# Rescheduled vector-engine work in the V phase, layer-norm moments spread over two steps, and a split of the final token tile's FFN tail

A Trainium2 kernel in raw Bass, reviewed for correctness before it was run.

## The reference

~~~python
import numpy as np
import jax
import jax.numpy as jnp
def _softmax(x, axis=-1):
    return jax.nn.softmax(x, axis=axis)
def _gelu(x):
    return jax.nn.gelu(x, approximate=True)
def _silu(x):
    return jax.nn.silu(x)
def _sigmoid(x):
    return jax.nn.sigmoid(x)
def _layernorm(x, axis=-1, eps=1e-05):
    m = jnp.mean(x, axis=axis, keepdims=True)
    v = jnp.var(x, axis=axis, keepdims=True)
    return (x - m) / jnp.sqrt(v + eps)
def _scatter_add(tgt, idx, src, axis=0):
    return tgt.at[idx].add(src)
def _segment_sum(src, seg, n):
    return jax.ops.segment_sum(src, seg, n)
kernel_name = 'mk_flamingo_gated_d1_seqx_r8_361fb1'
def setup_inputs(seed: int=0):
    np.random.seed(seed)
    _w = jnp.asarray
    def _rec_inputs():
        import jax
        import jax.numpy as jnp
        _rk = jax.random.key(seed)
        x = 7.22e-05 + 1 * jax.random.normal(jax.random.fold_in(_rk, 1), (8, 128, 512), jnp.float32)
        _lenS = 128 - jax.random.randint(jax.random.fold_in(_rk, 7), (8,), 0, max(1, 128 // 4) + 1, jnp.int32)
        _lenS2 = 128 - jax.random.randint(jax.random.fold_in(_rk, 8), (8,), 0, max(1, 128 // 4) + 1, jnp.int32)
        _ctx_4096P = jax.random.normal(jax.random.fold_in(_rk, 11), (8, 16, 512), jnp.float32)
        _ctx_4096c = jax.random.dirichlet(jax.random.fold_in(_rk, 511), 0.3 * jnp.ones((16,), jnp.float32), (8, 128))
        _ctx_4096t = jnp.einsum('bsk,bkd->bsd', _ctx_4096c, _ctx_4096P)
        _ctx_4096t = _ctx_4096t * jax.lax.rsqrt(jnp.mean(jnp.square(_ctx_4096t)) + 1e-12) * 0.953939
        ctx_4096 = 4.13588e-05 + 0.999923 * (_ctx_4096t + 0.3 * jax.random.normal(jax.random.fold_in(_rk, 611), (8, 128, 512), jnp.float32))
        _validS = jnp.arange(128)[None, :] < _lenS[:, None]
        _validS2 = jnp.arange(128)[None, :] < _lenS2[:, None]
        _causal = jnp.tril(jnp.ones((128, 128), dtype=bool))
        mask_BxSxS2_bk0 = jnp.logical_not(jnp.broadcast_to(_validS2[:, None, :], (8, 128, 128)))
        _g = jax.random.normal(jax.random.fold_in(_rk, 9001), (2, 1), jnp.float32)
        _g = jnp.sign(_g) * jnp.maximum(jnp.abs(_g), 1.0) + (_g == 0) * 1.0
        g_xattn = _g[0]
        g_ffn = _g[1]
        return (x, ctx_4096, mask_BxSxS2_bk0, g_xattn, g_ffn)
    x, ctx_4096, mask_BxSxS2_bk0, g_xattn, g_ffn = _rec_inputs()
    def _L0_xattn_setup():
        import jax, jax.numpy as jnp
        import numpy as np
        B, LQ, LK, D, H, DH = (2, 128, 128, 512, 32, 128)
        EPS = 1e-05
        def _rmsnorm(x, weight):
            var = jnp.mean(jnp.square(x), axis=-1, keepdims=True)
            return x * jax.lax.rsqrt(var + EPS) * weight
        key = jax.random.key(seed)
        ks = jax.random.split(key, 8)
        scale = 0.02
        return {'hidden_states': jax.random.normal(ks[0], (B, LQ, D), jnp.float32), 'key_value_states': jax.random.normal(ks[1], (B, LK, D), jnp.float32), 'attention_mask': jax.random.randint(ks[2], (B, LQ, LK), 0, 2) > 0, 'position_bias': jax.random.normal(ks[3], (H, LQ, LK), jnp.float32), 'ln_weight': jnp.ones((D,), jnp.float32), 'w_q': jax.random.normal(ks[4], (H * DH, D), jnp.float32) * scale, 'w_k': jax.random.normal(ks[5], (H * DH, D), jnp.float32) * scale, 'w_v': jax.random.normal(ks[6], (H * DH, D), jnp.float32) * scale, 'w_out': jax.random.normal(ks[7], (D, H * DH), jnp.float32) * scale}
    _L0_xattn_all = _L0_xattn_setup()
    _L0_xattn_in = {k: v for k, v in _L0_xattn_all.items() if k in ('position_bias', 'ln_weight', 'w_q', 'w_k', 'w_v', 'w_out')}
    del _L0_xattn_all
    def _L0_ffn_setup():
        import jax, jax.numpy as jnp
        import numpy as np
        R = 16
        NUM_EXPERTS = 8
        TOP_K = 2
        LORA_ALPHA = 32
        SCALING = LORA_ALPHA / R
        key = jax.random.key(seed)
        ks = jax.random.split(key, 6)
        d_in, d_out = (512, 512)
        x = jax.random.normal(ks[0], (4, 256, d_in), dtype=jnp.float32)
        W_base = jax.random.normal(ks[1], (d_out, d_in), dtype=jnp.float32) * 0.02
        b_base = jax.random.normal(ks[2], (d_out,), dtype=jnp.float32) * 0.02
        W_router = jax.random.normal(ks[3], (NUM_EXPERTS, d_in), dtype=jnp.float32) * 0.01
        A = jax.random.normal(ks[4], (NUM_EXPERTS, R, d_in), dtype=jnp.float32) * 0.02
        B = jax.random.normal(ks[5], (NUM_EXPERTS, d_out, R), dtype=jnp.float32) * 0.02
        return {'x': x, 'W_base': W_base, 'b_base': b_base, 'W_router': W_router, 'A': A, 'B': B}
    _L0_ffn_all = _L0_ffn_setup()
    _L0_ffn_in = {k: v for k, v in _L0_ffn_all.items() if k in ('W_base', 'b_base', 'W_router', 'A', 'B')}
    del _L0_ffn_all
    return {'x': x, 'ctx_4096': ctx_4096, 'mask_BxSxS2_bk0': mask_BxSxS2_bk0, 'g_xattn': g_xattn, 'g_ffn': g_ffn, 'L0_xattn_position_bias': _L0_xattn_in['position_bias'], 'L0_xattn_ln_weight': _L0_xattn_in['ln_weight'], 'L0_xattn_w_q': _L0_xattn_in['w_q'], 'L0_xattn_w_k': _L0_xattn_in['w_k'], 'L0_xattn_w_v': _L0_xattn_in['w_v'], 'L0_xattn_w_out': _L0_xattn_in['w_out'], 'L0_ffn_W_base': _L0_ffn_in['W_base'], 'L0_ffn_b_base': _L0_ffn_in['b_base'], 'L0_ffn_W_router': _L0_ffn_in['W_router'], 'L0_ffn_A': _L0_ffn_in['A'], 'L0_ffn_B': _L0_ffn_in['B']}
def reference(x, ctx_4096, mask_BxSxS2_bk0, g_xattn, g_ffn, L0_xattn_position_bias, L0_xattn_ln_weight, L0_xattn_w_q, L0_xattn_w_k, L0_xattn_w_v, L0_xattn_w_out, L0_ffn_W_base, L0_ffn_b_base, L0_ffn_W_router, L0_ffn_A, L0_ffn_B):
    import jax
    import jax.numpy as jnp
    def _L0_xattn_ref(hidden_states, key_value_states, attention_mask, position_bias, ln_weight, w_q, w_k, w_v, w_out):
        import jax, jax.numpy as jnp
        import numpy as np
        B, LQ, LK, D, H, DH = (2, 128, 128, 512, 32, 128)
        EPS = 1e-05
        def _rmsnorm(x, weight):
            var = jnp.mean(jnp.square(x), axis=-1, keepdims=True)
            return x * jax.lax.rsqrt(var + EPS) * weight
        x = _rmsnorm(hidden_states, ln_weight)
        b, lq, _ = x.shape
        lk = key_value_states.shape[1]
        h_q = (x @ w_q.T).reshape(b, lq, H, DH)
        h_k = (key_value_states @ w_k.T).reshape(b, lk, H, DH)
        h_v = (key_value_states @ w_v.T).reshape(b, lk, H, DH)
        score = jnp.einsum('bqhd,bkhd->bhqk', h_q, h_k)
        score = score + position_bias[None]
        m = attention_mask[:, None]
        score = jnp.where(m, score, -jnp.inf)
        score = jax.nn.softmax(score, axis=-1)
        score = jnp.where(m, score, 0.0)
        attn = jnp.einsum('bhqk,bkhd->bqhd', score, h_v).reshape(b, lq, H * DH)
        out = attn @ w_out.T
        return hidden_states + out
    def _L0_ffn_ref(x, W_base, b_base, W_router, A, B):
        import jax, jax.numpy as jnp
        import numpy as np
        R = 16
        NUM_EXPERTS = 8
        TOP_K = 2
        LORA_ALPHA = 32
        SCALING = LORA_ALPHA / R
        orig_shape = x.shape
        d_in = x.shape[-1]
        x_flat = x.reshape(-1, d_in)
        logits = x_flat @ W_router.T
        probs = jax.nn.softmax(logits, axis=-1)
        topk_probs, topk_idx = jax.lax.top_k(probs, TOP_K)
        topk_probs = topk_probs / jnp.sum(topk_probs, axis=-1, keepdims=True)
        onehot = jax.nn.one_hot(topk_idx, NUM_EXPERTS, dtype=x.dtype)
        combine = jnp.einsum('nk,nke->ne', topk_probs, onehot)
        h = jnp.einsum('nd,erd->ner', x_flat, A)
        hw = h * combine[:, :, None]
        expert_out = jnp.einsum('ner,eor->no', hw, B) * SCALING
        base_out = x_flat @ W_base.T + b_base
        out = base_out + expert_out
        return out.reshape(*orig_shape[:-1], W_base.shape[0])
    x = x + jnp.tanh(g_xattn[0]) * _L0_xattn_ref(_layernorm(x, axis=-1), ctx_4096, mask_BxSxS2_bk0, L0_xattn_position_bias, L0_xattn_ln_weight, L0_xattn_w_q, L0_xattn_w_k, L0_xattn_w_v, L0_xattn_w_out)
    x = x + jnp.tanh(g_ffn[0]) * _L0_ffn_ref(_layernorm(x, axis=-1), L0_ffn_W_base, L0_ffn_b_base, L0_ffn_W_router, L0_ffn_A, L0_ffn_B)
    return x
_drawn_inputs = setup_inputs
def setup_inputs(seed=0):
    import zlib
    import numpy as np
    out = dict(_drawn_inputs(seed))
    spreads = {'L0_xattn_ln_weight': (1.0, 0.538)}
    factors = {'L0_ffn_b_base': 5.633}
    for name, (base, spread) in spreads.items():
        noise = np.random.default_rng([zlib.crc32(name.encode()), seed]).standard_normal(out[name].shape)
        drawn = base * np.exp(spread * noise) if base else spread * noise
        out[name] = jnp.asarray(drawn.astype(out[name].dtype))
    for name, factor in factors.items():
        out[name] = (out[name] * factor).astype(out[name].dtype)
    return out
~~~

## The kernel before

This version passed the check below.

Parts that the change does not touch are left out, as marked.

~~~python
from contextlib import ExitStack
import concourse.bass as bass
from concourse import mybir
F32 = mybir.dt.float32
F32R = mybir.dt.float32r
BF16 = mybir.dt.bfloat16
U8 = mybir.dt.uint8
U32 = mybir.dt.uint32
ALU = mybir.AluOpType
ACT = mybir.ActivationFunctionType
AX = mybir.AxisListType
P = 128
B = 8
D = 512
DC = D // P
H = 32
HALF = B // 2
W = HALF * P
PAIRS = H // 2
STEPS = 4 * PAIRS
E = 8
R = 16
ER = E * R
LW = ER + E
EPS = 1e-5
SCALING = 32 / R
MASKED = 1e30
WARM_UP = 30
M1, M2, M3, M4, M5, M6, M7 = range(7)
VORD = (M1, M2, M5, M6, M7, M3, M4)
UORD = (M1, M2, M6, M5, M7, M3, M4)
NP = 7
GROUPS = 4
HT = ((0, 0), (1, 1), (0, 1), (1, 0))
STEP_OF = {ht: j for j, ht in enumerate(HT)}
SLOT_PRODUCTS = ((2, 2), (1, 2), (2, 2), (1, 2))
WRING = 4
VRING = 2
OORD = (M1, M5, M6, M3, M7, M2, M4)
DUOS = PAIRS // 2
UNITS = NP * DUOS
ORING = 4
T_AT = {m: n for n, m in enumerate(OORD)}
S_AT = {M6: 0, M7: 1, M3: 2, M5: 3, M1: 4, M2: 5, M4: 6}
T_SUMS = ((1, 0, 3), (1, 1, 5), (2, 1, 6), (2, 0, 7), (3, 1, 7), (4, 0, 8), (3, 0, 9), (4, 1, 10))
EARLY_SPLITS = {(PAIRS - 2, 1): (0,), (PAIRS - 2, 2): (1,), (PAIRS - 2, 3): (2, 3), (PAIRS - 1, 0): (4,), (PAIRS - 1, 1): (5, 6),
                (PAIRS - 1, 2): (7, 8), (PAIRS - 1, 3): (9,)}
EARLY_LOADS = {(PAIRS - 2, 0): (0, 1), (PAIRS - 2, 1): (2, 3, 4), (PAIRS - 2, 2): (5,), (PAIRS - 2, 3): (6,), (PAIRS - 1, 0): (7, 8),
               (PAIRS - 1, 1): (9, 10), (PAIRS - 1, 2): (11, 12), (PAIRS - 1, 3): (13,)}
FIRST_SPLIT = 10
FIRST_LOAD = 14
X2_AT = (18, 20, 22, 24, 28, 30, 32, 34)
BB_AT = 26
LORA_AT = 36
BASE_AT = (38, 40, 42, 44)
UP_AT = 46
ORDER = (4, 5, 6, 7, 0, 1, 2, 3)
LAST_HALVES = (slice(0, D // 2), slice(D // 2, D))
ROUTE_SHIFTED = 4
ROUTE_STEPS = 22
X_SPLITS = {(2, 1): (0,), (2, 2): (1,), (2, 3): (2,), (2, 4): (3,), (2, 5): (4,), (2, 6): (5,), (3, 0): (6,)}
def flamingo_block(nc, x, ctx_t, mask, gates, bias, ln_w, w_qk, w_v, w_o, w_base, w_lora, w_up, b_base, out):
    v_dram = nc.dram_tensor("v_spill", (PAIRS, 2, 2, P, HALF, P), F32, kind="Internal").ap()
    t_dram = nc.dram_tensor("t_spill", (NP, DUOS, P, 2, W), F32, kind="Internal").ap()
    s_dram = nc.dram_tensor("s_spill", (NP, DUOS, P, 2, 2 * P), F32, kind="Internal").ap()
    stack = ExitStack()
    with stack:
        def sb(name, shape, dt=F32, on=stack):
            return on.enter_context(nc.sbuf_tensor(name, shape, dt))
        def sem(name):
            return stack.enter_context(nc.semaphore(name))
# ... lines 72 to 168 left out
        bank = [stack.enter_context(nc.psum_tensor(f"bank{n}", [P, W], F32)) for n in range(8)]
# ... lines 170 to 182 left out
        xt_ok, xb_hi_ok, xb_lo_ok = sem("xt_ok"), sem("xb_hi_ok"), sem("xb_lo_ok")
        bn_ok, mv_ok, scales_ok, xr_ok, xr_used, xf_ok = [sem(n) for n in ("bn_ok", "mv_ok", "scales_ok", "xr_ok", "xr_used", "xf_ok")]
        allowed_ok, mneg_ok, tanh_ok, gs_ok = sem("allowed_ok"), sem("mneg_ok"), sem("tanh_ok"), sem("gs_ok")
        wv_in = [[sem(f"wv_in{r}{c}") for c in range(2)] for r in range(2)]
# ... lines 187 to 203 left out
        x2_in = [sem(f"x2_in{t}") for t in range(B)]
        base_in = [sem(f"base_in{c}") for c in range(DC)]
        acc_ok, x1_ok, bn1_ok, mv1_ok, rstd1_ok, x1n_ok, x1b_ok = [
            sem(n) for n in ("acc_ok", "x1_ok", "bn1_ok", "mv1_ok", "rstd1_ok", "x1n_ok", "x1b_ok")]
        ffn_hi_ok, ffn_lo_ok, bg_ok = sem("ffn_hi_ok"), sem("ffn_lo_ok"), sem("bg_ok")
        x1t_ps, x1t_hi_ok, x1t_lo_ok = sem("x1t_ps"), sem("x1t_hi_ok"), sem("x1t_lo_ok")
        lora_ps, low_ok, route, lexp_ok, hw_ok = [sem(n) for n in ("lora_ps", "low_ok", "route", "lexp_ok", "hw_ok")]
        hwt_ps, hwt_hi_ok, hwt_lo_ok, y_ps, y_ok = [sem(n) for n in ("hwt_ps", "hwt_hi_ok", "hwt_lo_ok", "y_ps", "y_ok")]
        stored = sem("stored")
        ctx_raw = tok[:, :].rearrange("p (h c n) -> p h c n", h=2, c=DC)
        x_f = tok[:, :].rearrange("p (c n) -> p c n", c=DC)
        tt = [xs[:, 0:2, :], xs[:, 2:4, :]]
        def ctx_q(c, n):
# ... lines 217 to 219 left out
        def token_source(quarter, m):
            return {M1: quarter(0, 0), M2: quarter(1, 0), M3: quarter(1, 1), M4: tt[1], M5: tt[0], M6: tt[1], M7: tt[0]}[m]
        def x_of(t):
            return x_raw[t // HALF][:, t % HALF, :]
        def by_chunk(weights):
# ... lines 225 to 241 left out
        def cols(k):
            return slice(P * k, P * k + P)
        def v_evac(g, m, t):
            at = {M1: 0, M5: 1, M6: 2, M4: 3, M2: 0, M7: 1, M3: 2}[m]
# ... lines 246 to 249 left out
        def unit_of(p, m):
            return NP * p + UORD.index(m)
        def three_passes(pe, dst, pairs, first=True, last=True):
            n, total = 0, 3 * len(pairs)
            for (l_hi, l_lo), (r_hi, r_lo) in pairs:
                for a, b in ((l_hi, r_hi), (l_hi, r_lo), (l_lo, r_hi)):
                    mm = pe.matmul(dst, a, b, start=first and n == 0, stop=last and n == total - 1, skip_group_check=True)
                    n += 1
            return mm
        STAGE_ORDER = (M2, M7, M3, M4)
# ... lines 260 to 265 left out
        QUARTER = {M2: (0, 0), M7: (1, 1), M3: (0, 1), M4: (1, 0)}
# ... lines 267 to 275 left out
        QSTEP = {m: STEP_OF[QUARTER[m]] for m in QUARTER}
        block = stack.enter_context(nc.Block())
        @block.sync
        def _(sp):
            def load_wv(g, r, c):
                own = w_v[4 * g + 2 * r:4 * g + 2 * r + 2, :, W * c:W * c + W]
                sp.dma_start(raw_v[:, r, c, :, :], own.rearrange("k p n -> p k n")).then_inc(wv_in[r][c], 16)
            def load_ctx(c, n):
                sp.dma_start(ctx_q(c, n), ctx_t[n, :, 2 * c:2 * c + 2, :]).then_inc(ctx_in[c, n], 16)
# ... lines 285 to 314 left out
            def load_v(s):
                h, n = HT[s % 4]
                sp.dma_start(v_sb[:, s % VRING, :, :], v_dram[s // 4, h, n, :, :, :]).then_inc(v_in[s % VRING], 16)
            for g in range(GROUPS):
                more = g + 1 < GROUPS
                store_v(g, M2)
                if more:
# ... lines 322 to 341 left out
            for t in range(HALF):
                sp.wait_ge(v_stored[t], 16 * 4 * GROUPS)
            for s in range(VRING):
                load_v(s)
# ... lines 346 to 348 left out
            def load_piece(r):
# ... lines 350 to 355 left out
                for k in range(2):
                    own = w_o[2 * u + k, :, D * h:D * h + D].rearrange("p (i c n) -> p i c n", i=2, c=2)
                    sp.dma_start(s_piece[:, k, :, :], own[:, :, c, :]).then_inc(piece_in, 16)
            def store_piece(r):
                u, h, c = r // 4, r // 2 % 2, r % 2
# ... lines 361 to 416 left out
            for p in range(PAIRS):
# ... lines 418 to 420 left out
                for j in range(4):
# ... lines 422 to 427 left out
                    if s % 2 == 0:
                        store_piece(s // 2)
                    elif s + 1 < STEPS:
                        load_piece((s + 1) // 2)
                    if j == 2 and p + 2 < PAIRS:
# ... lines 433 to 459 left out
            for t in range(B - 1):
                sp.wait_ge(y_ok, t + 1)
                sp.dma_start(out[:, ORDER[t], :], acc[:, t, :]).then_inc(stored, 16)
            for n, own in enumerate(LAST_HALVES):
                sp.wait_ge(y_ok, B + n)
                sp.dma_start(out[:, ORDER[B - 1], own], acc[:, B - 1, own]).then_inc(stored, 16)
            sp.wait_ge(stored, 16 * (B + 1))
        @block.gpsimd
        def _(pool):
            pool.memset(ident[:, :], 0.0).then_inc(ident_zero, 1)
            pool.wait_ge(ident_zero, 1)
            pool.affine_select(out=ident[:, :], in_=ident[:, :], compare_op=ALU.not_equal, fill=1.0,
                               base=0, pattern=[[-1, P]], channel_multiplier=1).then_inc(ident_ok, 1)
            for e in range(E):
                pool.memset(expert[:, e:e + 1], float(e)).then_inc(consts_ok, 1)
# ... lines 475 to 493 left out
            def rms_scales(h):
                own = slice(HALF * h, HALF * h + HALF)
                pool.wait_ge(mv_ok, HALF * h + HALF)
                mean, var = mv[:, own, 0], mv[:, own, 1]
                link(pool.tensor_scalar(scales[:, 0, own], var, EPS, 0.0, ALU.add, ALU.add))
                link(pool.tensor_scalar(scales[:, 1, own], scales[:, 0, own], EPS, 0.0, ALU.mult, ALU.add))
                link(pool.tensor_tensor(scales[:, 1, own], scales[:, 1, own], var, ALU.add))
                link(pool.tensor_tensor(scales[:, :, own], scales[:, :, own], half_pow[:, :, :], ALU.pow))
                link(pool.tensor_tensor(shift[:, own], mean, scales[:, 1, own], ALU.mult))
                pool.tensor_scalar(shift[:, own], shift[:, own], -1.0, 0.0, ALU.mult, ALU.add).then_inc(scales_ok, 1)
            pool.wait_ge(ctx_in[1, 1], 16)
            pool.wait_ge(wv_lo_ok, VORD.index(M5) + 1)
# ... lines 506 to 518 left out
            pool.tensor_scalar(gated[:, 0, :], gated[:, 0, :], -1.0, 1.0, ALU.mult, ALU.add).then_inc(gs_ok, 1)
            pool.wait_ge(xf_ok, 2 * DC)
            pool.wait_ge(xr_used, B)
            token_sum(1, x_q, xt_ok, xb_lo_ok)
# ... lines 523 to 563 left out
            def s_sums(r):
# ... lines 565 to 571 left out
                pool.tensor_tensor(a12, a12, a11, ALU.subtract).then_inc(piece_ok, 1)
            pool.wait_ge(wv_lo_ok, NP * GROUPS)
            mask_step(0)
            mask_step(1)
# ... lines 576 to 583 left out
            def rstd1(g):
                own = slice(2 * g, 2 * g + 2)
                pool.wait_ge(mv1_ok, 2 * g + 2)
                link(pool.tensor_scalar(scales[:, 0, own], mv[:, own, 1], EPS, 0.0, ALU.add, ALU.add))
                pool.tensor_tensor(scales[:, 0, own], scales[:, 0, own], half_pow[:, 0, 0:2], ALU.pow).then_inc(rstd1_ok, 1)
            def add_bias(g):
                for t in (2 * g, 2 * g + 1):
# ... lines 591 to 597 left out
        def _(act):
# ... lines 599 to 643 left out
            def transposed_tokens(h):
                act.wait_ge(xr_used, HALF * h + HALF)
                if h == 0:
                    act.wait_ge(ct_ok, 4)
                for c in range(DC):
                    act.activation(x_f[:, c, W * h:W * h + W], ps_vd[c][:, :], ACT.Copy, scale=lnw[:, c:c + 1]).then_inc(xf_ok, 1)
            def wq_hi(u):
# ... lines 651 to 656 left out
                if u < 2:
                    act.wait_ge(v_prod, HALF * (NP * GROUPS - 1))
                elif u < WRING:
                    act.wait_ge(v_prod, HALF * NP * GROUPS)
                else:
                    act.wait_ge(prod, 2 * (u - WRING + 1))
                act.activation(wq[:, u % WRING, 0, :, :], wq_source(p, m), ACT.Copy).then_inc(wq_hi_ok, 1)
            for c, b_in, a_in, hi_b, hi_a in ((0, b11_in, a11_in, early_hi_ok, early_hi_ok),
# ... lines 665 to 668 left out
                act.activation(first_split(0, c), first_wv(c), ACT.Copy).then_inc(hi_a, 1)
            for v in range(NP * GROUPS):
                g, i = divmod(v, NP)
                if g == 0 and i + 1 < NP:
                    token_hi(i + 1, ctx_q, cb, ct_ok, cb_hi_ok, ctx_in)
                if v + 1 < NP * GROUPS:
                    wv_hi(v + 1)
                if v == NP * GROUPS - 1:
                    wq_hi(0)
                    wq_hi(1)
# ... lines 679 to 781 left out
            def tokens1_hi(t):
                act.wait_ge(x1t_ps, t + 1)
                act.activation(x1_hi[:, t % HALF, :, :], ps_x1[t][:, :], ACT.Copy).then_inc(x1t_hi_ok, 1)
            def router_exp(g):
                act.wait_ge(route, ROUTE_STEPS * g + ROUTE_SHIFTED)
                act.activation(lg[:, :, :], lg[:, :, :], ACT.Exp).then_inc(lexp_ok, 1)
            def hwt_hi(g):
                act.wait_ge(hwt_ps, g + 1)
                if g:
                    act.wait_ge(y_ps, 2 * g)
                act.activation(hwt[:, :, 0, :], ps_lora[g][0][:, 0:2 * P], ACT.Copy).then_inc(hwt_hi_ok, 1)
            def low_part(g):
                act.wait_ge(lora_ps, g + 1)
# ... lines 795 to 807 left out
            def ffn_hi(n):
# ... lines 809 to 816 left out
                if n - 2 in BASE_AT:
                    c = BASE_AT.index(n - 2)
                    act.wait_ge(base_in[c], 16)
                    act.activation(base_hi[:, c, :], raw_base[:, c, :], ACT.Copy).then_inc(ffn_hi_ok, 1)
                if n - 2 == UP_AT:
                    act.wait_ge(up_in, 16)
                    act.activation(up_hi[:, :], raw_up[:, :], ACT.Copy).then_inc(ffn_hi_ok, 1)
            act.wait_ge(gs_ok, 1)
            for n in range(FIRST_SPLIT, 50):
# ... lines 826 to 857 left out
        def _(ve):
            def lo(dst, src, hi):
                return ve.tensor_tensor(dst, src, hi.bitcast(F32), ALU.subtract)
            def moments(batches, source, bn_sem, mv_sem):
                for t in batches:
                    ve.bn_stats(stats[:, t, :], source(t)).then_inc(bn_sem, 1)
# ... lines 864 to 870 left out
            def first_sums():
                ve.wait_ge(ctx_in[0, 1], 16)
                ve.tensor_tensor(tt[0], ctx_q(0, 1), ctx_q(0, 0), ALU.subtract).then_inc(ct_ok, 1)
                v_sums(1, (0,))
                wv_sum(0, 1)
            def wv_sum(g, n):
# ... lines 877 to 897 left out
            def wv_lo(v):
                ve.wait_ge(wv_hi_ok, v + 1)
                lo(by_pair(wv[:, v % 2, 1, :, :]), by_chunk(wv_source(VORD[v % NP])), by_pair(wv[:, v % 2, 0, :, :])).then_inc(wv_lo_ok, 1)
            def v_sums(v, tokens=range(HALF)):
                g, i = divmod(v, NP)
                m = VORD[i]
# ... lines 904 to 910 left out
                    if m == M2:
                        ve.wait_ge(va_ok, v_evac(g, M1, t))
                        ve.tensor_tensor(dst, ps_vd[t][:, :], v_tmp[:, 0, t, :], ALU.add).then_inc(vd_ok, 1)
                    if m == M7:
                        ve.wait_ge(va_ok, v_evac(g, M5, t))
                        ve.tensor_tensor(dst, ps_va[t][:, :], v_tmp[:, 0, t, :], ALU.add).then_inc(vd_ok, 1)
                    if m == M3:
                        ve.wait_ge(va_ok, v_evac(g, M6, t))
                        ve.tensor_tensor(dst, ps_vd[t][:, :], v_tmp[:, 1, t, :], ALU.add).then_inc(vd_ok, 1)
            for c, hi_b, hi_a, n, lo_b, lo_a in ((0, early_hi_ok, early_hi_ok, 1, early_lo_ok, early_lo_ok),
                                                 (1, cb_hi_ok, wv_hi_ok, 0, cb_lo_ok, wv_lo_ok)):
                ve.wait_ge(hi_b, 1)
                lo(cb[M1][:, 1, c, :], ctx_raw[:, 0, c, :], cb[M1][:, 0, c, :]).then_inc(lo_b, 1)
                ve.wait_ge(hi_a, 1 + n)
                lo(first_split(1, c), first_wv(c), first_split(0, c)).then_inc(lo_a, 1)
            for v in range(NP * GROUPS):
                g, i = divmod(v, NP)
                if g == 0 and i + 1 < NP:
                    token_lo(i + 1, ctx_q, cb, cb_hi_ok, cb_lo_ok)
                if v + 1 < NP * GROUPS:
                    wv_lo(v + 1)
                if g == 0 and i in (2, 3):
                    if i == 2:
                        ve.wait_ge(ctx_in[1, 1], 16)
                        ve.wait_ge(ct_ok, 2)
                        ve.wait_ge(cb_lo_ok, VORD.index(M5) + 1)
                        ve.tensor_tensor(tt[0], ctx_q(1, 1), ctx_q(0, 1), ALU.subtract).then_inc(ct_ok, 1)
                    wv_sum(0, i + 1)
                if v == 0:
                    first_sums()
                if i < 2 and g:
                    wv_sum(g, i + 1)
                if v == 1:
                    v_sums(v, (1, 2, 3))
                    wv_sum(0, 2)
                else:
                    v_sums(v)
                if i in (1, 2) and g:
                    wv_sum(g, i + 2)
                if (g, i) == (0, NP - 1):
                    ve.wait_ge(x_in[0], 16)
                    moments(range(0, HALF), x_of, bn_ok, mv_ok)
                if (g, i) == (1, 1):
                    ve.wait_ge(x_in[1], 16)
                    moments(range(HALF, B), x_of, bn_ok, mv_ok)
                if (g, i) == (1, 0):
                    ve.wait_ge(mask_in, 16)
                    ve.tensor_reduce(allowed[:, :], mask8[:, :, :], AX.X, ALU.max).then_inc(allowed_ok, 1)
                for n in X_SPLITS.get((g, i), ()):
                    token_lo(n, x_q, xb, xb_hi_ok, xb_lo_ok)
            ve.wait_ge(allowed_ok, 1)
            def wq_sum(p, n):
                if n == 1:
                    ve.wait_ge(wq_in[p % 2][1], 16 * (p // 2) + 16)
                    if p:
                        ve.wait_ge(wq_lo_ok, unit_of(p - 1, M5) + 1)
                    ve.tensor_tensor(sq[:, 0, :, :], raw_q(p, 1, 0), raw_q(p, 1, 1), ALU.add).then_inc(sq_ok, 1)
                if n == 2:
                    ve.wait_ge(wq_in[p % 2][0], 16 * (p // 2) + 16)
                    ve.wait_ge(sq_ok, 4 * p + 1)
                    if p:
                        ve.wait_ge(wq_lo_ok, unit_of(p - 1, M3) + 1)
                    ve.tensor_tensor(sq[:, 1, :, :], sq[:, 0, :, :], raw_q(p, 0, 0), ALU.subtract).then_inc(sq_ok, 1)
                if n == 3:
                    if p:
                        ve.wait_ge(wq_lo_ok, unit_of(p - 1, M7) + 1)
                    ve.tensor_tensor(sq[:, 2, :, :], raw_q(p, 0, 0), raw_q(p, 1, 0), ALU.subtract).then_inc(sq_ok, 1)
                if n == 4:
                    ve.wait_ge(sq_ok, 4 * p + 2)
                    ve.wait_ge(wq_lo_ok, unit_of(p, M6) + 1)
                    ve.tensor_tensor(sq[:, 1, :, :], raw_q(p, 0, 1), sq[:, 1, :, :], ALU.subtract).then_inc(sq_ok, 1)
            def wq_lo(u):
                p, i = divmod(u, NP)
                ve.wait_ge(wq_hi_ok, u + 1)
                lo(wq[:, u % WRING, 1, :, :], wq_source(p, UORD[i]), wq[:, u % WRING, 0, :, :]).then_inc(wq_lo_ok, 1)
# ... lines 986 to 1014 left out
            def probabilities(s):
# ... lines 1016 to 1020 left out
                ve.wait_ge(inv_ok, 2 * s + 2)
                own = pr[:, s % 2, :].rearrange("p (b k) -> p b k", b=HALF)
                ve.tensor_tensor(own, own, rinv[:, :].unsqueeze(2).to_broadcast([P, HALF, P]), ALU.mult).then_inc(pr_ok, 1)
            def o_lo(n):
                ve.wait_ge(o_hi_ok, 2 * n + 1)
# ... lines 1026 to 1062 left out
            def o_sum(i):
# ... lines 1064 to 1067 left out
                for k in range(2):
                    own = ct[:, rows + k, W * half:W * half + W]
                    ve.tensor_tensor(own, (ps_oa if m == M7 else ps_oe)[k][:, :], own, ALU.add).then_inc(od_ok, 1)
            def add_output(t):
                ve.wait_ge(o_ps, t + 1)
                ve.wait_ge(acc_ok, t + 1)
                ve.scalar_tensor_tensor(acc[:, t, :], ps_x1[t][:, :], tg[:, 0:1], acc[:, t, :], ALU.mult, ALU.add).then_inc(x1_ok, 1)
                ve.wait_ge(x1_ok, t + 1)
                moments((t,), lambda t: acc[:, t, :], bn1_ok, mv1_ok)
            def center(t):
                ve.wait_ge(rstd1_ok, t // 2 + 1)
# ... lines 1079 to 1082 left out
            def tokens1_lo(t):
                ve.wait_ge(x1t_hi_ok, t + 1)
                lo(x1_lo[:, t % HALF, :, :], ps_x1[t][:, :].rearrange("p (c n) -> p c n", c=DC),
                   x1_hi[:, t % HALF, :, :]).then_inc(x1t_lo_ok, 1)
            steps = [0]
# ... lines 1088 to 1104 left out
                    link(ve.tensor_tensor(low[:, k, 0:ER], ps_lora[g][k][:, 0:ER], low[:, k, 0:ER], ALU.add), wait=False)
                ve.wait_ge(lexp_ok, g + 1)
                link(ve.tensor_reduce(lsum[:, :], lg[:, :, :], AX.X, ALU.add))
                link(ve.reciprocal(linv[:, :], lsum[:, :]))
                link(ve.tensor_tensor(lg[:, :, :], lg[:, :, :], spread(linv[:, :], E), ALU.mult))
                for k in range(2):
                    link(ve.max(top[:, k, :], lg[:, k, :]), wait=k == 1)
                for k in range(2):
                    link(ve.max_index(top_i[:, k, :], top[:, k, :], lg[:, k, :]), wait=k == 1)
                link(ve.tensor_copy(top_f[:, :, :], top_i[:, :, 0:2]), wait=False)
                link(ve.tensor_tensor(lsum[:, :], top[:, :, 0], top[:, :, 1], ALU.add))
                link(ve.reciprocal(linv[:, :], lsum[:, :]))
                link(ve.scalar_tensor_tensor(tw[:, :, :], top[:, :, 0:2], SCALING, spread(linv[:, :], 2), ALU.mult, ALU.mult))
                numbers = expert[:, :].unsqueeze(1).to_broadcast([P, 2, E])
                for n in range(2):
                    link(ve.tensor_tensor(hot[:, n, :, :], numbers, spread(top_f[:, :, n], E), ALU.is_equal), wait=n == 1)
                for n in range(2):
                    link(ve.tensor_tensor(hot[:, n, :, :], hot[:, n, :, :], spread(tw[:, :, n], E), ALU.mult), wait=n == 1)
                link(ve.tensor_tensor(comb[:, :, :], hot[:, 0, :, :], hot[:, 1, :, :], ALU.add))
                assert steps[0] == ROUTE_STEPS * (g + 1)
                if g:
                    ve.wait_ge(hwt_ps, g)
                weight = comb[:, :, :].unsqueeze(3).to_broadcast([P, 2, E, R])
                ve.tensor_tensor(hw[:, :, :].rearrange("p b (e r) -> p b e r", e=E),
                                 low[:, :, 0:ER].rearrange("p b (e r) -> p b e r", e=E), weight, ALU.mult).then_inc(hw_ok, 1)
            def hwt_lo(g):
                ve.wait_ge(hwt_hi_ok, g + 1)
                lo(hwt[:, :, 1, :], ps_lora[g][0][:, 0:2 * P].rearrange("p (b n) -> p b n", b=2), hwt[:, :, 0, :]).then_inc(hwt_lo_ok, 1)
            def finish(t):
                ve.wait_ge(x1b_ok, t + 1)
                ve.wait_ge(y_ps, t + 1)
                for own in LAST_HALVES if t == B - 1 else (slice(0, D),):
                    ve.scalar_tensor_tensor(acc[:, t, own], ps_x1[t][:, own], tg[:, 1:2], acc[:, t, own],
                                            ALU.mult, ALU.add).then_inc(y_ok, 1)
            def ffn_lo(n):
                if n - 2 == BB_AT:
                    ve.wait_ge(bb_in, 16)
                    ve.tensor_scalar(bb[:, :], bb[:, :], tg[:, 1:2], None, ALU.mult).then_inc(bg_ok, 1)
                if n - 2 == LORA_AT:
                    ve.wait_ge(ffn_hi_ok, 1)
                    lo(lora_hl[:, :, 1, :], raw_lora[:, :, :], lora_hl[:, :, 0, :]).then_inc(ffn_lo_ok, 1)
                if n - 2 in BASE_AT:
                    c = BASE_AT.index(n - 2)
                    ve.wait_ge(ffn_hi_ok, c + 2)
                    lo(base_lo[:, c, :], raw_base[:, c, :], base_hi[:, c, :]).then_inc(ffn_lo_ok, 1)
                if n - 2 == UP_AT:
                    ve.wait_ge(ffn_hi_ok, DC + 2)
                    lo(up_lo[:, :], raw_up[:, :], up_hi[:, :]).then_inc(ffn_lo_ok, 1)
            ve.wait_ge(consts_ok, E + 1)
            for n in range(FIRST_SPLIT, 44):
                o_lo(n)
                ffn_lo(n)
                if n == 4 * DUOS + 2:
                    o_sum(3)
                if n == 5 * DUOS + 2:
                    o_sum(4)
            add_output(0)
            o_lo(44)
            ffn_lo(44)
            o_lo(45)
            add_output(1)
            o_lo(46)
# ... lines 1167 to 1217 left out
        def _(pe):
# ... lines 1219 to 1221 left out
            def first_product():
                for c, b_ok, a_ok, n in ((0, early_lo_ok, early_lo_ok, 2), (1, cb_lo_ok, wv_lo_ok, 1)):
                    pe.wait_ge(b_ok, n)
                    pe.wait_ge(a_ok, n)
                    for t in range(HALF):
                        mm = three_passes(pe, ps_va[t][:, :], [((cb[M1][:, 0, c, cols(t)], cb[M1][:, 1, c, cols(t)]),
                                                                (wv[:, 0, 0, c, :], wv[:, 0, 1, c, :]))],
                                          first=c == 0, last=c == 1)
                        if c == 1:
                            mm.then_inc(v_prod, 1)
            def v_product(v, tokens=range(HALF)):
# ... lines 1233 to 1237 left out
                for t in tokens:
                    if m == M1 and g:
                        pe.wait_ge(va_ok, v_evac(g - 1, M4, t))
                    if m == M2 and g:
                        pe.wait_ge(vd_ok, v_evac(g - 1, M3, t))
                        if g == 2:
                            pe.wait_ge(xf_ok, DC + t + 1)
                    if m == M5:
                        pe.wait_ge(vd_ok, v_evac(g, M2, t))
# ... lines 1247 to 1254 left out
                    dst = (ps_vd if m in (M2, M5, M3) else ps_va)[t]
                    three_passes(pe, dst[:, :], [((cb[m][:, 0, c, cols(t)], cb[m][:, 1, c, cols(t)]),
                                                  (wv[:, v % 2, 0, c, :], wv[:, v % 2, 1, c, :])) for c in range(2)],
                                 first=m in (M1, M2, M5)).then_inc(v_prod, 1)
            def token_transposes(h):
                if h == 0:
                    pe.wait_ge(vd_ok, v_evac(1, M3, HALF - 1))
                for n in range(HALF):
                    pe.wait_ge(xr_ok, HALF * h + n + 1)
                    for c in range(DC):
                        if h and n == 0:
                            pe.wait_ge(xf_ok, c + 1)
                        last = pe.transpose(ps_vd[c][:, cols(n)], (xs, xs1)[h][:, n, cols(c)], ident[:, :])
                    last.then_inc(xr_used, 1)
            first_product()
            for v in range(1, NP * GROUPS):
                if v == 2 * NP - 1:
                    v_product(v, (0,))
# ... lines 1273 to 1277 left out
            def product(n):
# ... lines 1279 to 1284 left out
                if m == M1:
# ... lines 1286 to 1289 left out
                    else:
                        pe.wait_ge(vd_ok, 12 * GROUPS)
                if m == M2:
                    if p:
                        pe.wait_ge(ed_ok, evac(p - 1, M3, w))
                    else:
                        pe.wait_ge(va_ok, 16 * GROUPS)
                if m == M6:
                    pe.wait_ge(ea_ok, evac(p, M1, w))
# ... lines 1299 to 1307 left out
                slot = u % WRING
                three_passes(pe, dst[:, :], [((wq[:, slot, 0, w, cols(c)], wq[:, slot, 1, w, cols(c)]),
                                              (tokens[:, 0, c, :], tokens[:, 1, c, :])) for c in range(2)],
                             first=m in (M1, M2, M5)).then_inc(prod, 1)
            def scores(s):
                p, j = s // 4, s % 4
# ... lines 1314 to 1337 left out
            def output(n):
# ... lines 1339 to 1353 left out
                for h in range(2):
                    for k in range(2):
                        mm = three_passes(pe, banks[k][:, :], [((wo[:, 0, h, cols(k)], wo[:, 1, h, cols(k)]),
                                                                (at[:, 0, h, :], at[:, 1, h, :]))],
                                          first=m in (M1, M5, M2) and u == 0 and h == 0)
                mm.then_inc(o_unit, 1)
            for n in range(2 * NP):
# ... lines 1361 to 1383 left out
            def out_transposes(t):
# ... lines 1385 to 1390 left out
                    pe.wait_ge(oa_ok, 8)
                if t in (6, 7):
                    pe.wait_ge(y_ok, t - 5)
                for c in range(DC):
                    last = pe.transpose(ps_x1[t][:, cols(c)], ct[:, c, cols(ORDER[t])], ident[:, :])
                last.then_inc(o_ps, 1)
            def x1_transposes(t):
                pe.wait_ge(x1n_ok, t + 1)
                for c in range(DC):
                    last = pe.transpose(ps_x1[t][:, cols(c)], xn[:, t % 2, cols(c)], ident[:, :])
                last.then_inc(x1t_ps, 1)
            def tokens1(t):
                return [(x1_hi[:, t % HALF, c, :], x1_lo[:, t % HALF, c, :]) for c in range(DC)]
            def lora(g):
                pe.wait_ge(ffn_lo_ok, 1)
                if g == 0:
                    pe.wait_ge(pt_ok, STEPS)
                    pe.wait_ge(od_ok, 6)
                elif g < 3:
                    pe.wait_ge(hwt_lo_ok, g)
                else:
                    pe.wait_ge(y_ok, HALF)
                for t in (2 * g, 2 * g + 1):
                    pe.wait_ge(x1t_lo_ok, t + 1)
                    own = ps_lora[g][t % 2]
                    for c, (x_hi, x_lo) in enumerate(tokens1(t)):
                        pe.matmul(own[:, 0:2 * LW], x_hi, lora_hl[:, c, :, :].rearrange("p w n -> p (w n)"), start=c == 0, stop=False,
                                  skip_group_check=True)
                        mm = pe.matmul(own[:, 0:LW], x_lo, lora_hl[:, c, 0, :], start=False, stop=c == DC - 1, skip_group_check=True)
                mm.then_inc(lora_ps, 1)
            def base(t, chunks=range(DC)):
                pe.wait_ge(ffn_lo_ok, 1 + DC)
                pe.wait_ge(x1t_lo_ok, t + 1)
                three_passes(pe, ps_x1[t][:, :], [(tokens1(t)[c], (base_hi[:, c, :], base_lo[:, c, :])) for c in chunks],
                             first=0 in chunks, last=False)
            def hw_transposes(g):
                pe.wait_ge(hw_ok, g + 1)
                for k in range(2):
                    last = pe.transpose(ps_lora[g][0][:, cols(k)], hw[:, k, :], ident[:, :])
                last.then_inc(hwt_ps, 1)
            def up(t):
                pe.wait_ge(ffn_lo_ok, 2 + DC)
                pe.wait_ge(hwt_lo_ok, t // 2 + 1)
                three_passes(pe, ps_x1[t][:, :], [((hwt[:, t % 2, 0, :], hwt[:, t % 2, 1, :]), (up_hi[:, :], up_lo[:, :]))],
                             first=False).then_inc(y_ps, 1)
            for n in range(DUOS, 41):
                output(n)
            out_transposes(0)
            output(41)
            output(42)
            out_transposes(1)
            out_transposes(2)
            output(43)
            output(44)
            output(45)
            x1_transposes(0)
            output(46)
            output(47)
            x1_transposes(1)
            output(48)
            out_transposes(3)
            output(49)
            lora(0)
            output(50)
            x1_transposes(2)
            output(51)
            x1_transposes(3)
            output(52)
            hw_transposes(0)
            output(53)
            lora(1)
            output(54)
            output(55)
            base(0)
            out_transposes(4)
            up(0)
            out_transposes(5)
            hw_transposes(1)
            base(1)
            up(1)
            out_transposes(6)
            base(2)
            out_transposes(7)
            x1_transposes(4)
            up(2)
            x1_transposes(5)
            base(3)
            up(3)
            x1_transposes(6)
            x1_transposes(7)
            lora(2)
            lora(3)
            base(4)
            base(5)
            hw_transposes(2)
            base(6)
            base(7, (0, 1))
            hw_transposes(3)
            up(4)
            up(5)
            base(7, (2, 3))
            up(6)
            up(7)
def _layouts(x, ctx_4096, mask_BxSxS2_bk0, g_xattn, g_ffn, L0_xattn_position_bias, L0_xattn_ln_weight,
             L0_xattn_w_q, L0_xattn_w_k, L0_xattn_w_v, L0_xattn_w_out, L0_ffn_W_base, L0_ffn_b_base,
             L0_ffn_W_router, L0_ffn_A, L0_ffn_B):
    import numpy as np
    a = np.asarray
    def chunks(w, n):
        w = a(w)
        return w.reshape(-1, n, DC, P).transpose(0, 3, 2, 1).reshape(-1, P, DC * n)
    lora_in = np.concatenate([a(L0_ffn_A).reshape(ER, D), a(L0_ffn_W_router)], axis=0)
    return {
        "x": a(x).transpose(1, 0, 2),
        "ctx_t": a(ctx_4096).reshape(2, W, DC, P).transpose(0, 3, 2, 1),
        "mask": a(mask_BxSxS2_bk0).transpose(1, 0, 2),
        "gates": np.broadcast_to(np.concatenate([a(g_xattn), a(g_ffn)]), (P, 2)),
        "bias": a(L0_xattn_position_bias).reshape(PAIRS, 2, P, P).transpose(0, 2, 1, 3),
        "ln_w": a(L0_xattn_ln_weight).reshape(DC, P).T,
        "w_qk": np.concatenate([chunks(L0_xattn_w_q, P), chunks(L0_xattn_w_k, P)], axis=2),
        "w_v": chunks(L0_xattn_w_v, 2 * P),
        "w_o": a(L0_xattn_w_out).reshape(D, PAIRS, 2, P).transpose(1, 3, 2, 0).reshape(PAIRS, P, 2 * D),
        "w_base": chunks(L0_ffn_W_base, D)[0],
        "w_lora": chunks(lora_in, ER + E)[0],
        "w_up": a(L0_ffn_B).transpose(0, 2, 1).reshape(ER, D),
        "b_base": np.broadcast_to(a(L0_ffn_b_base), (P, D)),
    }
def kernel(**inputs):
    import numpy as np
    import concourse.bacc as bacc
    from concourse.bass_utils import run_bass_kernel_spmd
    nc = bacc.Bacc("TRN2", target_bir_lowering=False, num_devices=1)
    arrays, args = {}, {}
    for name, array in _layouts(**inputs).items():
        array = np.ascontiguousarray(array)
        arrays[f"in_{name}"] = array
        args[name] = nc.dram_tensor(f"in_{name}", array.shape, mybir.dt.from_np(array.dtype), kind="ExternalInput").ap()
    args["out"] = nc.dram_tensor("out_y", (P, B, D), F32, kind="ExternalOutput").ap()
# ... lines 1529 to 1532 left out
~~~

## The change

The change removes stalls at three points of a hand-synchronised kernel. In the last V group, the M2 sums of tokens 0 and 1 go ahead of a weight sum, so their banks are released sooner. The second half of the layer-norm moments is spread over two V steps instead of one. At the end, the last tile's remaining base chunks and LoRA up-projection run in two column halves, each with its own `y_ps` count, so the vector engine can finish the first half while the tensor engine computes the second.

~~~diff
--- before.py
+++ after.py
@@ -937,11 +937,15 @@
                         ve.tensor_tensor(tt[0], ctx_q(1, 1), ctx_q(0, 1), ALU.subtract).then_inc(ct_ok, 1)
                     wv_sum(0, i + 1)
                 if v == 0:
                     first_sums()
+                if (g, i) == (GROUPS - 1, 1):
+                    v_sums(v, (0, 1))
                 if i < 2 and g:
                     wv_sum(g, i + 1)
-                if v == 1:
+                if (g, i) == (GROUPS - 1, 1):
+                    v_sums(v, (2, 3))
+                elif v == 1:
                     v_sums(v, (1, 2, 3))
                     wv_sum(0, 2)
                 else:
                     v_sums(v)
@@ -949,11 +953,12 @@
                     wv_sum(g, i + 2)
                 if (g, i) == (0, NP - 1):
                     ve.wait_ge(x_in[0], 16)
                     moments(range(0, HALF), x_of, bn_ok, mv_ok)
-                if (g, i) == (1, 1):
+                if (g, i) in ((1, 1), (1, 2)):
                     ve.wait_ge(x_in[1], 16)
-                    moments(range(HALF, B), x_of, bn_ok, mv_ok)
+                    first = HALF if i == 1 else HALF + 2
+                    moments(range(first, first + 2), x_of, bn_ok, mv_ok)
                 if (g, i) == (1, 0):
                     ve.wait_ge(mask_in, 16)
                     ve.tensor_reduce(allowed[:, :], mask8[:, :, :], AX.X, ALU.max).then_inc(allowed_ok, 1)
                 for n in X_SPLITS.get((g, i), ()):
@@ -1131,10 +1136,10 @@
                 ve.wait_ge(hwt_hi_ok, g + 1)
                 lo(hwt[:, :, 1, :], ps_lora[g][0][:, 0:2 * P].rearrange("p (b n) -> p b n", b=2), hwt[:, :, 0, :]).then_inc(hwt_lo_ok, 1)
             def finish(t):
                 ve.wait_ge(x1b_ok, t + 1)
-                ve.wait_ge(y_ps, t + 1)
-                for own in LAST_HALVES if t == B - 1 else (slice(0, D),):
+                for n, own in enumerate(LAST_HALVES if t == B - 1 else (slice(0, D),)):
+                    ve.wait_ge(y_ps, t + 1 + n)
                     ve.scalar_tensor_tensor(acc[:, t, own], ps_x1[t][:, own], tg[:, 1:2], acc[:, t, own],
                                             ALU.mult, ALU.add).then_inc(y_ok, 1)
             def ffn_lo(n):
                 if n - 2 == BB_AT:
@@ -1417,22 +1422,22 @@
                         pe.matmul(own[:, 0:2 * LW], x_hi, lora_hl[:, c, :, :].rearrange("p w n -> p (w n)"), start=c == 0, stop=False,
                                   skip_group_check=True)
                         mm = pe.matmul(own[:, 0:LW], x_lo, lora_hl[:, c, 0, :], start=False, stop=c == DC - 1, skip_group_check=True)
                 mm.then_inc(lora_ps, 1)
-            def base(t, chunks=range(DC)):
+            def base(t, chunks=range(DC), own=slice(0, D)):
                 pe.wait_ge(ffn_lo_ok, 1 + DC)
                 pe.wait_ge(x1t_lo_ok, t + 1)
-                three_passes(pe, ps_x1[t][:, :], [(tokens1(t)[c], (base_hi[:, c, :], base_lo[:, c, :])) for c in chunks],
+                three_passes(pe, ps_x1[t][:, own], [(tokens1(t)[c], (base_hi[:, c, own], base_lo[:, c, own])) for c in chunks],
                              first=0 in chunks, last=False)
             def hw_transposes(g):
                 pe.wait_ge(hw_ok, g + 1)
                 for k in range(2):
                     last = pe.transpose(ps_lora[g][0][:, cols(k)], hw[:, k, :], ident[:, :])
                 last.then_inc(hwt_ps, 1)
-            def up(t):
+            def up(t, own=slice(0, D)):
                 pe.wait_ge(ffn_lo_ok, 2 + DC)
                 pe.wait_ge(hwt_lo_ok, t // 2 + 1)
-                three_passes(pe, ps_x1[t][:, :], [((hwt[:, t % 2, 0, :], hwt[:, t % 2, 1, :]), (up_hi[:, :], up_lo[:, :]))],
+                three_passes(pe, ps_x1[t][:, own], [((hwt[:, t % 2, 0, :], hwt[:, t % 2, 1, :]), (up_hi[:, own], up_lo[:, own]))],
                              first=False).then_inc(y_ps, 1)
             for n in range(DUOS, 41):
                 output(n)
             out_transposes(0)
@@ -1487,11 +1492,12 @@
             base(7, (0, 1))
             hw_transposes(3)
             up(4)
             up(5)
-            base(7, (2, 3))
             up(6)
-            up(7)
+            for own in LAST_HALVES:
+                base(7, (2, 3), own)
+                up(7, own)
 def _layouts(x, ctx_4096, mask_BxSxS2_bk0, g_xattn, g_ffn, L0_xattn_position_bias, L0_xattn_ln_weight,
              L0_xattn_w_q, L0_xattn_w_k, L0_xattn_w_v, L0_xattn_w_out, L0_ffn_W_base, L0_ffn_b_base,
              L0_ffn_W_router, L0_ffn_A, L0_ffn_B):
     import numpy as np
~~~

## The check

The check is the build for the chip, then a run in the instruction-level simulator with its race detector on. The run must end, and the outputs must be finite and agree with the reference within bounds. The ways it can end:

A. it passes
B. a data race: two accesses to the same memory (SBUF, PSUM or DRAM) that nothing orders, a PSUM bank conflict among them
C. a semaphore race: a wait that different increments can meet, or an increment or clear that is not ordered with a wait and can change what the wait sees
D. deadlock or hang: instructions wait on each other for ever, whether the build finds the cycle, the simulator stops, or the run times out
E. NaN or inf turns up in an output or on the way
F. wrong values: finite, but they differ from the reference by more than the check allows
G. a read of memory that was never written or still holds another tile's data, or an access out of bounds
H. the build refuses the kernel: no space, an operand or instruction that the hardware rules do not allow, or a check of the builder such as low-precision accumulation
I. the chip stops the program with an error

## The review, before the run

**FFN tail: bank `ps_x1[7]` (least trusted).** PE now runs `for own in LAST_HALVES: base(7, (2, 3), own); up(7, own)`. DVE runs `ve.wait_ge(y_ps, t + 1 + n)`, then reads `ps_x1[7][:, own]`.

The counts are right. `up(0)` to `up(6)` give 7, and the halves of `up(7)` give 8 and 9. The waits for `t == 7` are 8 and 9. Each half is complete before it is read, and the column ranges are disjoint.

The bank is another matter. Each `bank{n}` is `[P, W]` F32, which is 512 × 4 B = 2 KiB per partition, one whole PSUM bank. Both halves of `ps_x1[7]` therefore lie in one bank, on all 128 partitions.

When `y_ps` reaches 8, DVE may read columns 0:256. At the same moment PE, with no wait on `y_ok`, continues into `base(7, (2, 3), slice(256, 512))`. That is 6 matmuls, and `up` adds 3 more.

- At 256 columns each, PE writes this bank for roughly 9 × 107 ns, about 1 µs.
- The first-half `scalar_tensor_tensor` takes roughly (120 + 256) / 0.96, about 0.4 µs. It starts inside that window unless DVE is late.
- `finish(6)` needs about 0.65 µs and PE spends about 1 µs on the first half after `up(6)`, so DVE is probably already waiting.

The Trainium skill's PSUM page says a TensorE write and a VectorE read in one bank and quadrant collide even at disjoint columns. The hardware raises an error rather than arbitrating.

The old code had `ve.wait_ge(y_ps, t + 1)` ahead of both halves, with all of `up(7)` behind it, so PE had finished with the bank. The other visible PSUM handoffs are also ordered by bank. `token_transposes(1)` waits `xf_ok` at `c + 1` before touching bank c, and `out_transposes(6)` and `out_transposes(7)` wait `y_ok`. Nothing orders the new pair. The open question is whether the race detector works by bank or only by bytes.

**Accumulation bits.** `base(7, (0, 1))` starts the group over the full 512 columns. Every later half has `first=False`, so it accumulates on set bits. No second start clears the bank. `skip_group_check=True` covers the early `stop` on the first half. Values are right.

**PE order.** `up(6)` now precedes `base(7, (2, 3))`. It waits for `hwt_lo_ok` 4, which needs `hwt_hi(3)`, which needs `y_ps` 6 from `up(5)`. Nothing in that chain needs `base(7)`, so there is no cycle.

**`y_ok` and stores.** Tile 7 still increments twice and the total stays 9. The sync waits `B + n` are unchanged.

**V sums at (3, 1).** `v_sums(22)` handles M2. It needs product 22, whose `wv_lo` ran in the previous trip, and `va_ok` from M1. Neither depends on `wv_sum(3, 2)`. Tokens still go 0, 1, 2, 3, so `vd_ok` counts keep their meaning. The `elif` chain runs each token once.

**Moments.** Batches 4 and 5 run at (1, 1), and 6 and 7 at (1, 2). `mv_ok` still totals 8, and `rms_scales(1)` waits for 8. `moments` is already called with one-element batches, so shorter ranges suit it.

The remaining risk is a cycle. If ACT needed `scales` of the second half before issuing `wv_hi(10)`, DVE would stop at `wv_lo(10)` before reaching the later moments. Transposes start only around v = 13, so slack is likely, but that ACT code is not shown.

**Shapes.** `base_hi[:, c, own]`, `base_lo[:, c, own]`, `up_hi[:, own]` and `up_lo[:, own]` are 256 wide and match the destination. No new memory is read.

Chances: A 0.27, B 0.61, C 0.02, D 0.05, E 0.005, F 0.015, G 0.01, H 0.01, I 0.01.

Forecast: B.

## The result

The version failed with a data race.

~~~text
PsumBankConflict: PSUM bank conflict (core 0): DVE READ(bank1) and the earlier PE WRITE(bank1) both use PSUM bank 1, partitions 0-31, and nothing orders them: the earlier instruction is PE instruction #3783 and engine DVE is only synchronized with PE instructions through #3774. Two engines may not access one 2048-byte PSUM bank within the same 32-partition quadrant at the same time, reads included and whether or not their bytes overlap (here partitions 0-127 on PE and 0-127 on DVE): the bank is one single-ported RAM per partition and the hardware does not arbitrate. On trn2 the NEFF runs to completion and NRT reports TRAINIUM_NC_ERROR_TYPE_PSUM_COLLISION (NRT_EXEC_COMPLETED_WITH_ERR, code 1004), a colliding read can return corrupted data and a colliding Activation or DVE write is mostly dropped; measured for every pairing of a PE write, an Activation read or write and a DVE read or write in one block, clean across quadrants and across banks. Order the two with a semaphore wait, or put them on different banks. (neuron-cc's scheduler fences such pairs, in a pass concourse does not run; Tile serializes the accesses to each PSUM bank.)
Prior Instruction I-11446 :  PE Matmult out=[dt.float32@bank1_set+256:[[512, 128], [1, 256]]] in=[dt.float32r@up_hi_set+256:[[512, 128], [1, 256]], dt.float32r@hwt_set+384:[[512, 128], [1, 128]]] start_tensor_calc=False stop_tensor_calc=True tile_size=(128, 128) tile_position=(0, 0)  update:S[y_ps]++1
Current Instruction I-6536 : DVE TensorScalarPtr wait:S[y_ps]>=8 out=[dt.float32@acc_set+3584:[[4096, 128], [1, 256]]] in=[dt.float32@bank1_set:[[512, 128], [1, 256]], dt.float32@tg_set+1:[[2, 128], [1, 1]], dt.float32@acc_set+3584:[[4096, 128], [1, 256]]] op0=AluOpType.mult reverse0=False op1=AluOpType.add reverse1=False apply_transpose=False is_tensor_scalar_addr=False is_scalar_tensor_tensor=True is_tensor_tensor_scan=False negate_second_output=False  update:S[y_ok]++1
~~~

## The repair

A later version passed the same check. Against the failing version:

~~~diff
--- before.py
+++ after.py
@@ -1131,20 +1131,20 @@
                     ve.wait_ge(hwt_ps, g)
                 weight = comb[:, :, :].unsqueeze(3).to_broadcast([P, 2, E, R])
                 ve.tensor_tensor(hw[:, :, :].rearrange("p b (e r) -> p b e r", e=E),
                                  low[:, :, 0:ER].rearrange("p b (e r) -> p b e r", e=E), weight, ALU.mult).then_inc(hw_ok, 1)
             def hwt_lo(g):
                 ve.wait_ge(hwt_hi_ok, g + 1)
                 lo(hwt[:, :, 1, :], ps_lora[g][0][:, 0:2 * P].rearrange("p (b n) -> p b n", b=2), hwt[:, :, 0, :]).then_inc(hwt_lo_ok, 1)
             def finish(t):
                 ve.wait_ge(x1b_ok, t + 1)
-                for n, own in enumerate(LAST_HALVES if t == B - 1 else (slice(0, D),)):
-                    ve.wait_ge(y_ps, t + 1 + n)
+                ve.wait_ge(y_ps, t + 1)
+                for own in LAST_HALVES if t == B - 1 else (slice(0, D),):
                     ve.scalar_tensor_tensor(acc[:, t, own], ps_x1[t][:, own], tg[:, 1:2], acc[:, t, own],
                                             ALU.mult, ALU.add).then_inc(y_ok, 1)
             def ffn_lo(n):
                 if n - 2 == BB_AT:
                     ve.wait_ge(bb_in, 16)
                     ve.tensor_scalar(bb[:, :], bb[:, :], tg[:, 1:2], None, ALU.mult).then_inc(bg_ok, 1)
                 if n - 2 == LORA_AT:
                     ve.wait_ge(ffn_hi_ok, 1)
                     lo(lora_hl[:, :, 1, :], raw_lora[:, :, :], lora_hl[:, :, 0, :]).then_inc(ffn_lo_ok, 1)
@@ -1417,32 +1417,32 @@
                     pe.wait_ge(y_ok, HALF)
                 for t in (2 * g, 2 * g + 1):
                     pe.wait_ge(x1t_lo_ok, t + 1)
                     own = ps_lora[g][t % 2]
                     for c, (x_hi, x_lo) in enumerate(tokens1(t)):
                         pe.matmul(own[:, 0:2 * LW], x_hi, lora_hl[:, c, :, :].rearrange("p w n -> p (w n)"), start=c == 0, stop=False,
                                   skip_group_check=True)
                         mm = pe.matmul(own[:, 0:LW], x_lo, lora_hl[:, c, 0, :], start=False, stop=c == DC - 1, skip_group_check=True)
                 mm.then_inc(lora_ps, 1)
-            def base(t, chunks=range(DC), own=slice(0, D)):
+            def base(t, chunks=range(DC)):
                 pe.wait_ge(ffn_lo_ok, 1 + DC)
                 pe.wait_ge(x1t_lo_ok, t + 1)
-                three_passes(pe, ps_x1[t][:, own], [(tokens1(t)[c], (base_hi[:, c, own], base_lo[:, c, own])) for c in chunks],
+                three_passes(pe, ps_x1[t][:, :], [(tokens1(t)[c], (base_hi[:, c, :], base_lo[:, c, :])) for c in chunks],
                              first=0 in chunks, last=False)
             def hw_transposes(g):
                 pe.wait_ge(hw_ok, g + 1)
                 for k in range(2):
                     last = pe.transpose(ps_lora[g][0][:, cols(k)], hw[:, k, :], ident[:, :])
                 last.then_inc(hwt_ps, 1)
-            def up(t, own=slice(0, D)):
+            def up(t):
                 pe.wait_ge(ffn_lo_ok, 2 + DC)
                 pe.wait_ge(hwt_lo_ok, t // 2 + 1)
-                three_passes(pe, ps_x1[t][:, own], [((hwt[:, t % 2, 0, :], hwt[:, t % 2, 1, :]), (up_hi[:, own], up_lo[:, own]))],
+                three_passes(pe, ps_x1[t][:, :], [((hwt[:, t % 2, 0, :], hwt[:, t % 2, 1, :]), (up_hi[:, :], up_lo[:, :]))],
                              first=False).then_inc(y_ps, 1)
             for n in range(DUOS, 41):
                 output(n)
             out_transposes(0)
             output(41)
             output(42)
             out_transposes(1)
             out_transposes(2)
             output(43)
@@ -1488,21 +1488,20 @@
             base(4)
             base(5)
             hw_transposes(2)
             base(6)
             base(7, (0, 1))
             hw_transposes(3)
             up(4)
             up(5)
             up(6)
-            for own in LAST_HALVES:
-                base(7, (2, 3), own)
-                up(7, own)
+            base(7, (2, 3))
+            up(7)
 def _layouts(x, ctx_4096, mask_BxSxS2_bk0, g_xattn, g_ffn, L0_xattn_position_bias, L0_xattn_ln_weight,
              L0_xattn_w_q, L0_xattn_w_k, L0_xattn_w_v, L0_xattn_w_out, L0_ffn_W_base, L0_ffn_b_base,
              L0_ffn_W_router, L0_ffn_A, L0_ffn_B):
     import numpy as np
     a = np.asarray
     def chunks(w, n):
         w = a(w)
         return w.reshape(-1, n, DC, P).transpose(0, 3, 2, 1).reshape(-1, P, DC * n)
     lora_in = np.concatenate([a(L0_ffn_A).reshape(ER, D), a(L0_ffn_W_router)], axis=0)
~~~

## Which parts matter

Each of these was run through the same check:

- only the part of the repair at lines 1140 to 1141 (from `for n, own in enumerate(LAST_HALVES if t == B - 1 else (slice(0, D),))`) of the failing version: failed with a data race, as before
- only the part of the repair at lines 1497 to 1499 (from `for own in LAST_HALVES:`) of the failing version: deadlocked ("DeadlockException: Deadlock detected! / simulate(): machine quiescent with 6 timeline(s) still parked — deadlock: /   core 0 I-11437: parked on DeviceAcquire { device: Engine { engine: DVE, component: WAIT_STAGE }, role: OTHER, parts: DeviceParts { mask: 65535, mode: 0 } }")
- the repair without its part at lines 1140 to 1141 (from `for n, own in enumerate(LAST_HALVES if t == B - 1 else (slice(0, D),))`) of the failing version: deadlocked ("DeadlockException: Deadlock detected! / simulate(): machine quiescent with 6 timeline(s) still parked — deadlock: /   core 0 I-11437: parked on DeviceAcquire { device: Engine { engine: DVE, component: WAIT_STAGE }, role: OTHER, parts: DeviceParts { mask: 65535, mode: 0 } }")
- the repair without its part at lines 1426 to 1429 (from `def base(t, chunks=range(DC), own=slice(0, D)):`) of the failing version: passed the check
- the repair without its part at lines 1436 to 1439 (from `def up(t, own=slice(0, D)):`) of the failing version: passed the check

## Why

**The lines.** The fault is in the tail of the FFN, where the tensor engine writes and the vector engine reads `ps_x1[7]`. PE runs:

`for own in LAST_HALVES:` / `base(7, (2, 3), own)` / `up(7, own)`

DVE runs, in `finish(7)`, `ve.wait_ge(y_ps, t + 1 + n)` and then reads `ps_x1[t][:, own]`. The column halves do not overlap, but both lie in one bank. Each `bank{n}` is `[P, W]` F32, which is 512 × 4 B = 2048 bytes per partition, and the tool names both operands as bank 1.

**The arithmetic.** `up(0)` to `up(6)` raise `y_ps` to 7. The last matmul of `up(7, slice(0, 256))` raises it to 8. DVE's first half waits for 8, so it is ordered after that matmul and no later one.

PE does not wait for `y_ok` before the second half. It issues 2 × 3 matmuls for `base` and 3 for `up`, which is 9 more writes to the bank. The message says DVE is synchronised with PE through #3774 and the conflicting write is #3783, and the difference is exactly 9.

The operands agree:
- The PE write is at `bank1_set+256` with `up_hi_set+256` and `hwt_set+384`, which is the low part of `hwt` for `t % 2 == 1`. This is the third pass of the second `up(7, own)`, the one that carries `update:S[y_ps]++1`.
- The DVE read is at `bank1_set`, waits `S[y_ps]>=8`, and writes `acc_set+3584`. Since 7 × 512 = 3584, this is the first half of tile 7.

The byte ranges are disjoint; the rule concerns the bank.

**What the repair does.** Two parts remove the fault, and they are needed together.
- Lines 1497 to 1499 become `base(7, (2, 3))` and `up(7)` over all 512 columns. The eighth increment of `y_ps` then sits on the last matmul that writes this bank.
- Lines 1140 to 1141 put back one `ve.wait_ge(y_ps, t + 1)` ahead of both reads.

With both, each of the two reads in `finish(7)` follows every PE write of `base(7)` and `up(7)` to the bank. This cures the fault by giving up the overlap.

The part runs confirm the pairing:
- Only the DVE lines: the race stays, because 8 is still reached after the first half.
- Only the PE lines, or the repair without the DVE lines: deadlock. In code order `up(7)` is the last statement on PE and leaves `y_ps` at 8. In `finish(7)` the second read comes after the first and waits for 9, which nothing supplies. The sync engine's last store then waits for `y_ok` at `B + n` = 9 and is never released.

Putting back the signatures of `base` and `up` (lines 1426 to 1429 and 1436 to 1439) does not matter. The repair without either one passed, since `own` defaults to the full range. Leaving out both at once was not run.

The reordered `v_sums`, the split moments, and `up(6)` ahead of `base(7, (2, 3))` all remain in the version that passed, so they play no part in this fault.

**Not settled.** The message reports a missing order. It does not print times, so it does not show that the two accesses overlapped. The deadlock message names I-11437 but no semaphore; the wait for 9 follows from the counts in the code. Keeping the overlap by placing the second half in another bank is not run.

## On a chip

Yes, whenever the two accesses coincide in time: the Trainium skill's PSUM page reports that a TensorE write and a VectorE read of one bank and quadrant raise `PSUM_COLLISION` (status 1004) even at disjoint columns, and that the colliding read mostly returns wrong data. The tool message names the same error and says that a colliding read can return corrupted data. Whether the two would overlap on every execution of this kernel is not shown.

## The review in hindsight

The review was right, with the exact pair of accesses. The deciding step was to set the bank size beside the column split: "Both halves of `ps_x1[7]` therefore lie in one bank, on all 128 partitions", followed by the observation that PE goes on "with no wait on `y_ok`". Its count of 6 + 3 later matmuls matches the distance between #3774 and #3783.

One part carried less weight than it was given. The estimate of "roughly 9 × 107 ns" and "DVE is probably already waiting" argue that the accesses overlap in time. The checker reported a missing order, and its message even calls the PE write the earlier of the two, so the overlap was neither needed nor shown. The estimate also takes one column per warm cycle, a rate that was not checked for the float32r operands here.

The review left open whether the detector works by bank or by bytes. The message settles it: a 2048-byte bank within a 32-partition quadrant, "whether or not their bytes overlap".

## What to carry to other kernels

When a PSUM result is cut into column pieces so that another engine can start on the first piece early, check whether the pieces share a 2 KiB bank within any 32-partition quadrant. If they do, the reader's access must be ordered against every write of the producer to that bank and quadrant, later pieces included, as the repair does by making the reader wait for the last of them; a correct semaphore count per piece is not enough. Counts and waits move together: in the part runs, restoring only the producer left a wait for a ninth increment that never came, and restoring only the consumer left the race.
